# A change to a kernel

A Trainium2 kernel in Tile. Each change is traced through the code before it is run; then its result is given, and at the end why.

## The reference

~~~python
import numpy as np
import jax
import jax.numpy as jnp
def _softmax(x, axis=-1):
    return jax.nn.softmax(x, axis=axis)
def _gelu(x):
    return jax.nn.gelu(x, approximate=True)
def _silu(x):
    return jax.nn.silu(x)
def _sigmoid(x):
    return jax.nn.sigmoid(x)
def _layernorm(x, axis=-1, eps=1e-05):
    m = jnp.mean(x, axis=axis, keepdims=True)
    v = jnp.var(x, axis=axis, keepdims=True)
    return (x - m) / jnp.sqrt(v + eps)
def _scatter_add(tgt, idx, src, axis=0):
    return tgt.at[idx].add(src)
def _segment_sum(src, seg, n):
    return jax.ops.segment_sum(src, seg, n)
kernel_name = 'mk_prb_d1_jaxref_r2_9d93a5'
def setup_inputs(seed: int=0):
    np.random.seed(seed)
    _w = jnp.asarray
    def _L0_attn_setup():
        import jax, jax.numpy as jnp
        import numpy as np
        import math
        BATCH, SEQLEN, DMODEL, NSTATE, DFF = (4, 1024, 512, 16, 2048)
        EPS = 1e-06
        def rmsnorm(x, scale):
            return x * jax.lax.rsqrt(jnp.mean(x * x, axis=-1, keepdims=True) + EPS) * scale
        def ssm_scan(u, A_ssm, B_ssm, C_ssm, D_ssm):
            dt = jnp.exp(jnp.linspace(math.log(0.001), math.log(0.1), NSTATE))
            expA = jnp.exp(A_ssm)
            dA = jnp.exp(-expA * dt)
            dB = B_ssm * (1.0 - dA) / expA
            def step(s, u_t):
                s = s * dA + u_t[..., None] * dB
                y = jnp.einsum('bdn,dn->bd', s, C_ssm)
                return (s, y)
            s0 = jnp.zeros((u.shape[0], DMODEL, NSTATE), dtype=u.dtype)
            _, ys = jax.lax.scan(step, s0, jnp.transpose(u, (1, 0, 2)))
            return jnp.transpose(ys, (1, 0, 2)) + u * D_ssm
        key = jax.random.key(seed)
        ks = jax.random.split(key, 6)
        return {'x': jax.random.normal(ks[0], (BATCH, SEQLEN, DMODEL), jnp.float32), 'A_ssm': jax.random.normal(ks[1], (DMODEL, NSTATE), jnp.float32), 'B_ssm': jax.random.normal(ks[2], (DMODEL, NSTATE), jnp.float32), 'C_ssm': jax.random.normal(ks[3], (DMODEL, NSTATE), jnp.float32), 'D_ssm': jnp.zeros((DMODEL,), jnp.float32), 'scale1': jnp.ones((DMODEL,), jnp.float32), 'scale2': jnp.ones((DMODEL,), jnp.float32), 'w1': jax.random.normal(ks[4], (DMODEL, DFF), jnp.float32) * 0.02, 'b1': jnp.zeros((DFF,), jnp.float32), 'w2': jax.random.normal(ks[5], (DFF, DMODEL), jnp.float32) * 0.02, 'b2': jnp.zeros((DMODEL,), jnp.float32)}
    _L0_attn_in = _L0_attn_setup()
    def _L0_ffn_setup():
        import jax, jax.numpy as jnp
        import numpy as np
        BLOCK = 16
        _GRID = jnp.array([0.0, 0.5, 1.0, 1.5, 2.0, 3.0, 4.0, 6.0], dtype=jnp.float32)
        _MID = jnp.array([0.25, 0.75, 1.25, 1.75, 2.5, 3.5, 5.0], dtype=jnp.float32)
        def fp4_quant_dequant(x):
            shape = x.shape
            xb = x.reshape(shape[:-1] + (shape[-1] // BLOCK, BLOCK))
            scale = jnp.max(jnp.abs(xb), axis=-1, keepdims=True) / 6.0
            scale = jnp.maximum(scale, jnp.float32(1e-12))
            xn = xb / scale
            idx = jnp.searchsorted(_MID, jnp.abs(xn))
            q = _GRID[idx] * jnp.sign(xn) * scale
            return q.reshape(shape)
        def fp4_linear(x, w):
            xq = fp4_quant_dequant(x)
            wq = fp4_quant_dequant(w)
            return jnp.einsum('bsk,nk->bsn', xq, wq)
        key = jax.random.key(seed)
        k1, k2, k3, k4 = jax.random.split(key, 4)
        H, I = (512, 1408)
        x = jax.random.normal(k1, (4, 2048, H), dtype=jnp.float32)
        w_gate = jax.random.normal(k2, (I, H), dtype=jnp.float32) * 0.02
        w_up = jax.random.normal(k3, (I, H), dtype=jnp.float32) * 0.02
        w_down = jax.random.normal(k4, (H, I), dtype=jnp.float32) * 0.02
        return {'x': x, 'w_gate': w_gate, 'w_up': w_up, 'w_down': w_down}
    _L0_ffn_in = _L0_ffn_setup()
    _d = {'L0_attn_x': _L0_attn_in['x'], 'L0_attn_A_ssm': _L0_attn_in['A_ssm'], 'L0_attn_B_ssm': _L0_attn_in['B_ssm'], 'L0_attn_C_ssm': _L0_attn_in['C_ssm'], 'L0_attn_D_ssm': _L0_attn_in['D_ssm'], 'L0_attn_scale1': _L0_attn_in['scale1'], 'L0_attn_scale2': _L0_attn_in['scale2'], 'L0_attn_w1': _L0_attn_in['w1'], 'L0_attn_b1': _L0_attn_in['b1'], 'L0_attn_w2': _L0_attn_in['w2'], 'L0_attn_b2': _L0_attn_in['b2'], 'L0_ffn_w_gate': _L0_ffn_in['w_gate'], 'L0_ffn_w_up': _L0_ffn_in['w_up'], 'L0_ffn_w_down': _L0_ffn_in['w_down']}
    _x0 = _d['L0_attn_x']
    _d['L0_attn_x'] = jax.random.normal(jax.random.fold_in(jax.random.key(seed), 1), (2, 4096, 512), dtype=_x0.dtype)
    del _x0
    return _d
def reference(L0_attn_x, L0_attn_A_ssm, L0_attn_B_ssm, L0_attn_C_ssm, L0_attn_D_ssm, L0_attn_scale1, L0_attn_scale2, L0_attn_w1, L0_attn_b1, L0_attn_w2, L0_attn_b2, L0_ffn_w_gate, L0_ffn_w_up, L0_ffn_w_down):
    def _L0_attn_ref(x, A_ssm, B_ssm, C_ssm, D_ssm, scale1, scale2, w1, b1, w2, b2):
        import jax, jax.numpy as jnp
        import numpy as np
        import math
        BATCH, SEQLEN, DMODEL, NSTATE, DFF = (4, 1024, 512, 16, 2048)
        EPS = 1e-06
        def rmsnorm(x, scale):
            return x * jax.lax.rsqrt(jnp.mean(x * x, axis=-1, keepdims=True) + EPS) * scale
        def ssm_scan(u, A_ssm, B_ssm, C_ssm, D_ssm):
            dt = jnp.exp(jnp.linspace(math.log(0.001), math.log(0.1), NSTATE))
            expA = jnp.exp(A_ssm)
            dA = jnp.exp(-expA * dt)
            dB = B_ssm * (1.0 - dA) / expA
            def step(s, u_t):
                s = s * dA + u_t[..., None] * dB
                y = jnp.einsum('bdn,dn->bd', s, C_ssm)
                return (s, y)
            s0 = jnp.zeros((u.shape[0], DMODEL, NSTATE), dtype=u.dtype)
            _, ys = jax.lax.scan(step, s0, jnp.transpose(u, (1, 0, 2)))
            return jnp.transpose(ys, (1, 0, 2)) + u * D_ssm
        x = x + ssm_scan(rmsnorm(x, scale1), A_ssm, B_ssm, C_ssm, D_ssm)
        h = rmsnorm(x, scale2)
        h = jax.nn.gelu(h @ w1 + b1, approximate=False) @ w2 + b2
        return x + h
    def _L0_ffn_ref(x, w_gate, w_up, w_down):
        import jax, jax.numpy as jnp
        import numpy as np
        BLOCK = 16
        _GRID = jnp.array([0.0, 0.5, 1.0, 1.5, 2.0, 3.0, 4.0, 6.0], dtype=jnp.float32)
        _MID = jnp.array([0.25, 0.75, 1.25, 1.75, 2.5, 3.5, 5.0], dtype=jnp.float32)
        def fp4_quant_dequant(x):
            shape = x.shape
            xb = x.reshape(shape[:-1] + (shape[-1] // BLOCK, BLOCK))
            scale = jnp.max(jnp.abs(xb), axis=-1, keepdims=True) / 6.0
            scale = jnp.maximum(scale, jnp.float32(1e-12))
            xn = xb / scale
            idx = jnp.searchsorted(_MID, jnp.abs(xn))
            q = _GRID[idx] * jnp.sign(xn) * scale
            return q.reshape(shape)
        def fp4_linear(x, w):
            xq = fp4_quant_dequant(x)
            wq = fp4_quant_dequant(w)
            return jnp.einsum('bsk,nk->bsn', xq, wq)
        gate = fp4_linear(x, w_gate)
        y = fp4_linear(x, w_up)
        h = jax.nn.silu(gate) * y
        return fp4_linear(h, w_down)
    x = L0_attn_x
    xn = _layernorm(x, axis=-1)
    x = x + _L0_attn_ref(xn, L0_attn_A_ssm, L0_attn_B_ssm, L0_attn_C_ssm, L0_attn_D_ssm, L0_attn_scale1, L0_attn_scale2, L0_attn_w1, L0_attn_b1, L0_attn_w2, L0_attn_b2) + _L0_ffn_ref(xn, L0_ffn_w_gate, L0_ffn_w_up, L0_ffn_w_down)
    return x
_drawn_inputs = setup_inputs
def setup_inputs(seed=0):
    import zlib
    import numpy as np
    out = dict(_drawn_inputs(seed))
    spreads = {'L0_attn_D_ssm': (0.0, 0.1),
     'L0_attn_scale1': (1.0, 0.2),
     'L0_attn_scale2': (1.0, 0.6),
     'L0_attn_b1': (0.0, 0.318),
     'L0_attn_b2': (0.0, 0.1)}
    factors = {}
    for name, (base, spread) in spreads.items():
        noise = np.random.default_rng([zlib.crc32(name.encode()), seed]).standard_normal(out[name].shape)
        drawn = base * np.exp(spread * noise) if base else spread * noise
        out[name] = jnp.asarray(drawn.astype(out[name].dtype))
    for name, factor in factors.items():
        out[name] = (out[name] * factor).astype(out[name].dtype)
    return out
~~~

## The kernel

This version passes the check below. Parts that the changes do not touch are left out, as marked.

~~~python
# ... lines 1 to 5 stand in the diff
from concourse import bass_utils, mybir
from concourse.masks import make_identity
F16 = mybir.dt.float16
F32 = mybir.dt.float32
I32 = mybir.dt.int32
AF = mybir.ActivationFunctionType
ALU = mybir.AluOpType
AX = mybir.AxisListType
PSUM = bass.MemoryType.PSUM
DRAM = bass.MemoryType.DRAM
P = 128
D = 512
NST = 16
NT = 64
NSEQ = 2
G = 64
def dram_at(ap, offset, pattern):
    return bass.AP(ap.tensor, ap.offset + offset, pattern)
S11 = 2048.0
S14 = 16384.0
MAGIC = 1.5 * 2.0**22
BIAS = 1.0 - 2.0**-22
DFF = 2048
I = 1408
NB = I // 16
KC = D // P
KI = I // P
KF = DFF // P
HMAX = 22.75
RMAX = bass.bass_isa.ReduceOp.max
def pow2_of(nc, out, x):
    nc.vector.tensor_scalar(out.bitcast(I32), x.bitcast(I32), 0x7F800000, None, ALU.bitwise_and)
def scale_pair(nc, pool, m, target, tag, width=1):
    p2 = pool.tile([P, width], F32, name=tag + "_p2")
    nc.vector.tensor_scalar(p2, m, 1e-30, 1e30, ALU.max, ALU.min)
    pow2_of(nc, p2, p2)
    inv = pool.tile([P, width], F32, name=tag + "_inv")
    nc.vector.tensor_scalar(inv, p2, 1.0 / target, None, ALU.mult)
    f = pool.tile([P, width], F32, name=tag + "_f")
    nc.vector.reciprocal(f, inv)
    return f, inv
@contextmanager
def ordered(tc, *engines):
# ... lines 49 to 51 left out
    for eng in engines:
        prev = None
        for i in traced[n0:]:
            if i.engine == eng.engine:
                if prev is not None:
# ... lines 57 to 62 stand in the diff
def ssm(tc, consts, big, x, a_in, b_in, c_in, d_in, s1_in, y_dram, side, start):
# ... lines 64 to 70 stand in the diff
        co = ctx.enter_context(tc.tile_pool(name="sco", bufs=1))
# ... lines 72 to 94 stand in the diff
        mask8 = co.tile([P, 8], F32, name="mask8")
        nc.gpsimd.memset(mask8, 1.0)
        nc.gpsimd.affine_select(out=mask8, in_=mask8, compare_op=ALU.is_ge, fill=0.0, base=0,
                                pattern=[[-NST, 8]], channel_multiplier=1)
        nc.gpsimd.affine_select(out=mask8, in_=mask8, compare_op=ALU.is_ge, fill=0.0, base=NST - 1,
                                pattern=[[NST, 8]], channel_multiplier=-1)
# ... lines 101 to 106 left out
        for i in range(3):
            pair = []
            for h in "hl":
                bd = co.tile([P, 8, NSEQ, CH], F16, name=f"bd{h}{i}")
                nc.gpsimd.memset(bd[:, :, :, 0:1], 0.0)
                pair.append(bd)
            bds.append(pair)
        kds = []
        for i in range(2):
# ... lines 116 to 129 stand in the diff
            gp.tensor_scalar(e, e, 1.0 / k, 1.0, ALU.mult, ALU.add)
        gp.tensor_tensor(e, e, z, ALU.mult)
# ... lines 132 to 154 stand in the diff
            nc.vector.bn_aggr(mv[:, j, :], st)
        def factors(c0, nb, mv):
            sl = slice(c0, c0 + nb)
            nc.gpsimd.tensor_copy(mean[:, sl], mv[:, :nb, 0])
# ... lines 159 to 170 left out
            fu = ln.tile([P, 16], F32, tag="fu", name=f"fu{c0}")
            nc.vector.scalar_tensor_tensor(fu[:, :nb], tt[:, 1, :nb], S11, rr[:, 1, :nb], ALU.mult, ALU.mult)
            nm = ln.tile([P, 16], F32, tag="nm", name=f"nm{c0}")
            nc.vector.scalar_tensor_tensor(nm[:, :nb], mv[:, :nb, 0], -1.0, fu[:, :nb], ALU.mult, ALU.mult)
# ... lines 175 to 181 stand in the diff
            else:
                nc.scalar.activation(ut, bigf[:, :, c, :], AF.Identity, scale=fu[:, j : j + 1],
                                     bias=nm[:, j : j + 1])
            uts[c] = ut
        def put_hi(c):
            last["s"] = nc.scalar.copy(bigh[:, :, c, :, 0], uts[c]).ins
        def put_lo(c):
            eng = nc.vector if c % 8 in (0, 2, 6) else nc.gpsimd
            last[eng] = eng.tensor_tensor(bigh[:, :, c, :, 1], uts.pop(c), bigh[:, :, c, :, 0], ALU.subtract).ins
        batches, c0 = [], 0
        for nb in (2, 4, 8, 12, 12, 12, 8, 6):
# ... lines 193 to 225 left out
        if True:
            fac = None
            for k in range(4):
                fac = run_batch(k, fac)
# ... lines 230 to 245 stand in the diff
            nc.vector.tensor_tensor(mm[:G, :], mm[:G, :], ms, ALU.max)
            nc.gpsimd.partition_all_reduce(mm, mm, channels=P, reduce_op=RMAX)
            fk, ifk = scale_pair(nc, co, mm, S14, "fk")
            iy = co.tile([P, 1], F32, name="iy")
            nc.vector.tensor_scalar(iy, ifk, 1.0 / S11, None, ALU.mult)
# ... lines 251 to 257 stand in the diff
            csT = co.tile([P, G], F32, name="csT")
            for src, dst in ((da, daT), (cb, cbT), (cs2, csT)):
                pt = ps.tile([P, G], F32, tag="pk", name="pt_" + dst.name)
                nc.tensor.transpose(pt, src, ident[:G, :G])
# ... lines 262 to 293 left out
                ph = wk.tile([P, GB, P], F16, tag="ph", name=f"ph{b}")
# ... lines 295 to 326 left out
        stage = ctx.enter_context(tc.tile_pool(name="fst", bufs=1))
# ... lines 328 to 348 left out
            sc = wk.tile([P, NSEQ, CH], F32, tag="sc", name=f"sc{g}")
# ... lines 350 to 371 left out
            py = ps.tile([P, 8, NT], F32, tag="py", name=f"py{g}", bufs=2)
# ... lines 373 to 379 left out
        def stage_q(g, py, bd):
            eh, el = blocks[g // GB][:2]
            i = g % GB
            nc.tensor.matmul(py, eh[:, i, :], bd[0], start=False, stop=False, skip_group_check=True)
            nc.tensor.matmul(py, eh[:, i, :], bd[1], start=False, stop=False, skip_group_check=True)
            nc.tensor.matmul(py, el[:, i, :], bd[0], start=False, stop=True, skip_group_check=True)
# ... lines 386 to 393 stand in the diff
        for g in range(G):
            if g % GB == 2 and g // GB + 1 < NBLK:
                blocks[g // GB + 1] = coef(g // GB + 1)
# ... lines 397 to 399 left out
                vsb = stage_v(g + 1)
            py = stage_t(g, tts[g])
            if g + 1 < G:
# ... lines 403 to 425 stand in the diff
def amax16(nc, out, x):
    nc.vector.tensor_reduce(out, x.rearrange("p (b j) -> p b j", j=16), AX.X, ALU.max,
                            apply_absolute_value=True)
def ffn1_weights(tc, pool, stage, ps, consts, s2_in, w1, b1, w2, b2, W):
    nc = tc.nc
    ident = consts["ident"]
    w1h, w1l, w2h, w2l = W["w1h"], W["w1l"], W["w2h"], W["w2l"]
    s2 = stage.tile([P, KC], F32, name="s2")
# ... lines 434 to 436 left out
    b2b = W["b2b"] = pool.tile([P, D], F32, name="b2b")
    nc.gpsimd.dma_start(b2b, dram_at(b2, 0, [[0, P], [1, D]]))
    b1t = W["b1t"] = pool.tile([P, KF], F32, name="b1t")
# ... lines 440 to 525 stand in the diff
    parts = [(i, k0, min(D, k - k0)) for i in range(n // P) for k0 in range(0, k, D)]
    tot = n // P * k // 16
    am = wk.tile([P, tot], F32, tag="wam", name=tag + "am", bufs=1)
    def blocks(i, k0, kw):
        at = (i * k + k0) // 16
        return slice(at, at + kw // 16)
    for i, k0, kw in parts:
        raw = wk.tile([P, kw], F32, tag="qraw", name=f"{tag}r{i}_{k0}")
# ... lines 534 to 540 left out
    sc = wk.tile([P, tot], F32, tag="wsc", name=tag + "sc", bufs=1)
    block_scales(nc, am, sc, am)
    nc.vector.tensor_scalar(sc, sc, f, None, ALU.mult)
    yield
    for i, k0, kw in parts:
# ... lines 546 to 556 stand in the diff
    nc = tc.nc
    xf = x.rearrange("b s d -> (b s) d")
    mean, rstd, rowi = consts["mean"], consts["rstd"], consts["rowi"]
    GT = 4
    T = GT * P
    with ExitStack() as ctx:
# ... lines 563 to 568 stand in the diff
            amax16(nc, am, xn)
# ... lines 570 to 629 stand in the diff
            for k in range(KC):
                nc.tensor.matmul(z, W["w1h"][:, k, sl], hTh[:, k, :], start=(k == 0), stop=False)
                nc.tensor.matmul(z, W["w1h"][:, k, sl], hTl[:, k, :], start=False, stop=False)
                nc.tensor.matmul(z, W["w1l"][:, k, sl], hTh[:, k, :], start=False, stop=(k == KC - 1))
            ge = wk.tile([P, T], F32, tag="ge", name=f"ge{i}_{f}")
            nc.scalar.activation(ge, z, AF.Gelu, bias=W["b1t"][:, f : f + 1], scale=W["zsc"])
            gh = wk.tile([P, T], F16, tag="gh", name=f"gh{i}_{f}", bufs=3)
            gl = wk.tile([P, T], F16, tag="gl", name=f"gl{i}_{f}", bufs=3)
            nc.vector.tensor_scalar(gh, ge, W["cg"][:, f : f + 1], None, ALU.mult)
# ... lines 639 to 657 stand in the diff
                    os = [po.tile([P, D], F32, tag=f"o{j}", name=f"o{i}_{j}") for j in range(GT)]
                gh, gl = gq.pop((i, f))
                for j in range(GT):
                    js = slice(j * P, (j + 1) * P)
                    nc.tensor.matmul(os[j], gh[:, js], W["w2h"][:, f, :], start=(f == 0), stop=False)
# ... lines 663 to 674 stand in the diff
    NW = 352
# ... lines 676 to 685 stand in the diff
        pd = ctx.enter_context(tc.tile_pool(name="qpd", bufs=2, space=PSUM))
        def xload(c):
            xT = wk.tile([P, 2, KC, P], F16, tag="xT", name=f"qxT{c}", bufs=3)
            nc.sync.dma_start(xT.rearrange("p h k t -> p (h k t)"), xq_dram[c])
            return xT[:, 0], xT[:, 1]
        def gateup(c, xh, xl):
            h = hs[c % 2]
            am = wk.tile([P, NB], F32, tag="ham", name=f"ham{c}")
# ... lines 694 to 707 left out
        def hquant(c, h, am):
            sc = wk.tile([P, NB], F32, tag="hsc", name=f"hsc{c}")
# ... lines 710 to 717 left out
            nc.vector.tensor_scalar(sc, sc, f, None, ALU.mult)
            un = wk.tile([P, 1], F32, tag="hun", name=f"hun{c}")
            nc.vector.tensor_tensor(un, m, Q["id"], ALU.mult)
# ... lines 721 to 727 stand in the diff
        def down(c, hth, htl, un):
            rt = wk.tile([P, D], F32, tag="rt", name=f"rt{c}")
            nc.sync.dma_start(rt, r_dram[c * P : (c + 1) * P, :])
# ... lines 731 to 740 left out
        for c in range(NT + 1):
            if c < NT:
                h, am = gateup(c, *xq.pop(c))
# ... lines 744 to 748 left out
def whole(tc, x, a_in, b_in, c_in, d_in, s1, s2, w1, b1, w2, b2, wg, wu, wd, out):
    nc = tc.nc
    with ExitStack() as ctx:
        cp = ctx.enter_context(tc.tile_pool(name="cp", bufs=1))
# ... lines 753 to 763 stand in the diff
        half = big.bitcast(F16)
        BLK = 2 * NT * P
        def view(at, k, n):
            return half[:, at : at + k * n].rearrange("p (k n) -> p k n", k=k)
        W = dict(w2h=view(0, KF, D), w2l=view(BLK // 2, KF, D),
                 w1h=view(BLK, KC, DFF), w1l=view(BLK + BLK // 2, KC, DFF))
# ... lines 770 to 776 left out
        W["free"] = 0
        work = []
# ... lines 779 to 785 stand in the diff
        def put_gu(h, l):
            def put(i, k0, kn, hi, lo):
                nc.sync.dma_start_transpose(h[:, :, i * P : (i + 1) * P], hi)
# ... lines 789 to 797 left out
        def bg():
            wk = wkp[0]
            yield from fp4_weight(tc, cp, wk, wg, put_gu(Q["gh"], Q["gl"]), "ig", Q)
            yield from fp4_weight(tc, cp, wk, wu, put_gu(Q["uh"], Q["ul"]), "iu", Q)
            for n in ("ig", "iu"):
                nc.vector.tensor_scalar(Q[n], Q[n], 1.0 / S11, None, ALU.mult)
# ... lines 804 to 812 stand in the diff
            raise AssertionError("FP4 weights not done")
        fp4(tc, consts, Q, big, xq_dram, r_dram, out)
# ... lines 815 to 818 left out
def kernel(**inputs):
# ... lines 820 to 826 left out
    for name in _INS:
        a = _np.ascontiguousarray(inputs[name])
        arrays[f"in_{name}_dram"] = a
        args.append(nc.dram_tensor(f"in_{name}_dram", a.shape, _mybir.dt.from_np(a.dtype), kind="ExternalInput").ap())
    for i, (shape, dtype) in enumerate(_OUTS):
        dt = _mybir.dt.from_np(_np.dtype(dtype))
        args.append(nc.dram_tensor(f"out_{i}_dram", shape, dt, kind="ExternalOutput").ap())
# ... lines 834 to 838 left out
~~~

## The check

Each version is built for the chip and then run in the instruction-level simulator with its race detector on. The run must end, and the outputs must be finite and agree with the reference within bounds. A version can fail by a data race, a semaphore race, a deadlock, NaN or inf, wrong values, a read of memory that it has not written, or a refusal by the build. The simulator fills memory that was never written with NaN and refuses most reads of bytes that still belong to an earlier tile. Tile gives a tile its slot at its first write; tiles of one tag take their slots in the order in which the code first writes them, while other ready work may be reordered; a deadlock over slots is found when the kernel is built. The race detector takes semaphore waits and drains, with what follows from them, as order. Queue order serves between TensorE's matmuls and transposes, except in the row-tile case below; on another engine it does not order a compute instruction's write after an earlier compute instruction's read, whatever the distance. It also counts as data races, when nothing orders them, two engines on one PSUM bank and 32-partition quadrant, reads included; two matmuls from different row tiles of one tiling mode into one bank and quadrant; and two Pool instructions in which different Q7 cores both read or both write the same 16 partitions, the cores being counted from each operand's start partition. A wait on an engine's compute instruction covers its earlier compute instructions. Most reads of SBUF or PSUM bytes last written under another tensor's name are refused, padding included.

## Change 1, to the kernel above

~~~diff
--- before.py
+++ after.py
@@ -1,5 +1,6 @@
 import math
 from contextlib import ExitStack, contextmanager
+from itertools import chain
 import numpy as np
 import concourse.bass as bass
 import concourse.tile as tile
@@ -57,6 +58,8 @@
                     tc.add_manual_dep(i, prev.name, mybir.DependencyInfo(
                         mybir.DependencyClass.NoSync, mybir.DependencyReason.DATA), reason="order")
                 prev = i
+def put_y(eng, y_dram, bigf, j, q):
+    eng.dma_start(y_dram[q].rearrange("(c p) (j d) -> p j c d", p=P, d=P)[:, j], bigf[:, j, 4 * q : 4 * q + 4, :])
 GB = 8
 NBLK = G // GB
 CH = NT // NSEQ
@@ -64,7 +67,6 @@
     nc = tc.nc
     ident = consts["ident"]
     xv = x.rearrange("b s d -> (b s) d").rearrange("(c p) (j d) -> p j c d", p=P, d=P)
-    yv = y_dram.rearrange("(c p) (j d) -> p j c d", p=P, d=P)
     bigf = big.rearrange("p (j c d) -> p j c d", j=KC, c=NT)
     bigh = big.bitcast(F16).rearrange("p (j c d h) -> p j c d h", j=KC, c=NT, h=2)
     with ExitStack() as ctx:
@@ -72,23 +74,25 @@
         wk = ctx.enter_context(tc.tile_pool(name="swk", bufs=2))
         ps = ctx.enter_context(tc.tile_pool(name="sps", bufs=1, space=PSUM))
         dr = ctx.enter_context(tc.tile_pool(name="sdr", bufs=1, space=DRAM))
-        a_t = co.tile([G, P], F32, name="a_t")
-        b_t = co.tile([G, P], F32, name="b_t")
-        c_t = co.tile([G, P], F32, name="c_t")
-        s1_t = co.tile([G, 8], F32, name="s1_t")
-        d_t = co.tile([G, 8], F32, name="d_t")
+        lnx = ExitStack()
+        ln = lnx.enter_context(tc.tile_pool(name="lnp", bufs=2))
+        a_t = ln.tile([G, P], F32, name="a_t", bufs=1)
+        b_t = ln.tile([G, P], F32, name="b_t", bufs=1)
+        c_t = ln.tile([G, P], F32, name="c_t", bufs=1)
+        s1_t = ln.tile([G, 8], F32, name="s1_t", bufs=1)
+        d_t = ln.tile([G, 8], F32, name="d_t", bufs=1)
         nc.gpsimd.dma_start(a_t, a_in.rearrange("(g c) n -> g (c n)", c=8))
         nc.gpsimd.dma_start(b_t, b_in.rearrange("(g c) n -> g (c n)", c=8))
         nc.gpsimd.dma_start(c_t, c_in.rearrange("(g c) n -> g (c n)", c=8))
         nc.gpsimd.dma_start(s1_t, s1_in.rearrange("(g c) -> g c", c=8))
         nc.gpsimd.dma_start(d_t, d_in.rearrange("(g c) -> g c", c=8))
-        s1row = co.tile([1, D], F32, name="s1row")
+        s1row = ln.tile([1, D], F32, name="s1row", bufs=1)
         drow = co.tile([1, D], F32, name="drow")
         nc.gpsimd.dma_start(s1row, s1_in.rearrange("(o d) -> o d", o=1))
         nc.gpsimd.dma_start(drow, d_in.rearrange("(o d) -> o d", o=1))
         for c in range(NT):
             nc.sync.dma_start(bigf[:, :, c, :], xv[:, :, c, :])
-        dt_t = co.tile([G, 8, NST], F32, name="dt_t")
+        dt_t = ln.tile([G, 8, NST], F32, name="dt_t", bufs=1)
         lin = np.linspace(np.float32(math.log(0.001)), np.float32(math.log(0.1)), NST, dtype=np.float32)
         for n in range(NST):
             nc.gpsimd.memset(dt_t[:, :, n : n + 1], float(np.exp(lin[n])))
@@ -116,14 +120,14 @@
             kd = co.tile([GB * 8, 2 * P, 2], F16, name=f"kd{i}")
             nc.gpsimd.memset(kd[:, P:, :], 0.0)
             kds.append(kd)
-        ea = co.tile([G, P], F32, name="ea")
+        ea = ln.tile([G, P], F32, name="ea", bufs=1)
         nc.scalar.activation(ea, a_t, AF.Exp)
-        z = co.tile([G, P], F32, name="z")
+        z = ln.tile([G, P], F32, name="z", bufs=1)
         gp = nc.gpsimd
         gp.tensor_tensor(z, ea, dt_t.rearrange("g c n -> g (c n)"), ALU.mult)
         nc.vector.tensor_scalar(z, z, 128.0, -1.0 / 256.0, ALU.min, ALU.mult)
-        e = co.tile([G, P], F32, name="e")
-        e2 = co.tile([G, P], F32, name="e2")
+        e = ln.tile([G, P], F32, name="e", bufs=1)
+        e2 = ln.tile([G, P], F32, name="e2", bufs=1)
         gp.tensor_scalar(e, z, 1.0 / 9.0, 1.0, ALU.mult, ALU.add)
         for k in range(8, 1, -1):
             gp.tensor_tensor(e, e, z, ALU.mult)
@@ -132,23 +136,21 @@
         for k in range(8):
             gp.tensor_scalar(e2, e, 1.0, 2.0, ALU.mult, ALU.add)
             gp.tensor_tensor(e, e, e2, ALU.mult)
-        da = co.tile([G, P], F32, name="da")
+        da = ln.tile([G, P], F32, name="da", bufs=1)
         gp.tensor_scalar(da, e, 1.0, 1.0, ALU.mult, ALU.add)
-        rea = co.tile([G, P], F32, name="rea")
+        rea = ln.tile([G, P], F32, name="rea", bufs=1)
         nc.vector.reciprocal(rea, ea)
-        cs = co.tile([G, P], F32, name="cs")
+        cs = ln.tile([G, P], F32, name="cs", bufs=1)
         gp.tensor_tensor(
             cs.rearrange("g (c n) -> g c n", n=NST), c_t.rearrange("g (c n) -> g c n", n=NST),
             s1_t.unsqueeze(2).to_broadcast([G, 8, NST]), ALU.mult,
         )
         gp.tensor_tensor(cs, cs, b_t, ALU.mult)
         gp.tensor_tensor(cs, cs, rea, ALU.mult)
-        cb = co.tile([G, P], F32, name="cb")
+        cb = ln.tile([G, P], F32, name="cb", bufs=1)
         gp.tensor_scalar(cb, da, -1.0, 1.0, ALU.mult, ALU.add)
         gp.tensor_tensor(cb, cb, cs, ALU.mult)
         mean, rstd = consts["mean"], consts["rstd"]
-        lnx = ExitStack()
-        ln = lnx.enter_context(tc.tile_pool(name="lnp", bufs=2))
         def bn(c, mv, j):
             st = ln.tile([P, 6], F32, tag="st", name=f"st{c}", bufs=4)
             nc.vector.bn_stats(st, bigf[:, :, c, :])
@@ -175,7 +177,7 @@
             return fu, nm
         uts, last = {}, {}
         def put_u(c, fu, nm, j):
-            ut = ln.tile([P, KC, P], F32, tag="ut", name=f"ut{c}", bufs=7)
+            ut = ln.tile([P, KC, P], F32, tag="ut", name=f"ut{c}", bufs=6)
             if c % 8 in (1, 3, 5):
                 nc.vector.tensor_scalar(ut, bigf[:, :, c, :], mean[:, c : c + 1], fu[:, j : j + 1],
                                         ALU.subtract, ALU.mult)
@@ -230,16 +232,16 @@
             behind = ExitStack()
             behind.enter_context(tc.issue_after(last[nc.vector]))
             behind.enter_context(tc.issue_after(last["s"]))
-            kb = co.tile([G, 8], F32, name="kb")
+            kb = ln.tile([G, 8], F32, name="kb", bufs=1)
             nc.vector.tensor_reduce(kb, cb.rearrange("g (c n) -> g c n", n=NST), AX.X, ALU.add,
                                     apply_absolute_value=True)
             nc.vector.tensor_tensor(d_t, d_t, s1_t, ALU.mult)
-            da8 = co.tile([G, 8], F32, name="da8")
+            da8 = ln.tile([G, 8], F32, name="da8", bufs=1)
             nc.scalar.activation(da8, d_t, AF.Abs)
             nc.vector.tensor_tensor(kb, kb, da8, ALU.add)
             mm = co.tile([P, 1], F32, name="mm")
             nc.vector.memset(mm, 0.0)
-            ms = co.tile([G, 1], F32, name="msb")
+            ms = ln.tile([G, 1], F32, name="msb", bufs=1)
             nc.vector.tensor_reduce(ms, cs, AX.X, ALU.max, apply_absolute_value=True)
             nc.vector.tensor_scalar(ms, ms, HMAX / 8.0, None, ALU.mult)
             nc.vector.tensor_reduce(mm[:G, :], kb, AX.X, ALU.max)
@@ -251,7 +253,7 @@
             nc.vector.tensor_scalar(cb, cb, fk[:G, :], None, ALU.mult)
             nc.vector.tensor_tensor(drow, drow, s1row, ALU.mult)
             nc.vector.tensor_scalar(drow, drow, fk[:1, :], S14, ALU.mult, ALU.mult)
-            cs2 = co.tile([G, P], F32, name="cs2")
+            cs2 = ln.tile([G, P], F32, name="cs2", bufs=1)
             nc.vector.scalar_tensor_tensor(cs2, cb, 2.0**-28, da, ALU.mult, ALU.mult)
             daT = co.tile([P, G], F32, name="daT")
             cbT = co.tile([P, G], F32, name="cbT")
@@ -386,8 +388,8 @@
             d = 8 * g
             nc.scalar.activation(bigf[:, d // P, :, d % P : d % P + 8], py.rearrange("p j c -> p c j"), AF.Copy,
                                  scale=iy)
-        def write_y(j, q):
-            nc.scalar.dma_start(yv[:, j, 4 * q : 4 * q + 4, :], bigf[:, j, 4 * q : 4 * q + 4, :])
+        def write_y(eng, j, q):
+            put_y(eng, y_dram, bigf, j, q)
         vsb = stage_v(0)
         bd = stage_s(0, vsb)
         tts = [load_t(0), load_t(1)]
@@ -403,23 +405,23 @@
                 bd2 = stage_s(g + 1, vsb)
             stage_q(g, py, bd)
             bd = bd2
-            if g >= 16:
-                write_y(g // 16 - 1, g % 16)
+            if 16 <= g < 50:
+                write_y(nc.scalar, g // 16 - 1, g % 16)
             side(g)
-        for q in range(16):
-            write_y(KC - 1, q)
+        for q in range(2):
+            write_y(nc.scalar, KC - 1, q)
         side(G)
 def block_scales(nc, amax, sc, inv):
     nc.vector.tensor_scalar(sc, amax, 1.0 / 6.0, 1e-12, ALU.mult, ALU.max)
     nc.vector.reciprocal(inv, sc)
     nc.vector.tensor_scalar(inv, inv, BIAS, None, ALU.mult)
-def quant(nc, x, v, a, t, inv, sc, hi, lo, nb):
+def quant(nc, x, v, a, inv, sc, hi, lo, nb):
     def b3(ap):
         return ap.rearrange("p (b j) -> p b j", j=16)
     nc.vector.tensor_tensor(b3(v), b3(x), inv.unsqueeze(2).to_broadcast([P, nb, 16]), ALU.mult)
     nc.scalar.activation(a, v, AF.Abs, scale=2.0**22)
-    nc.vector.scalar_tensor_tensor(t, a, MAGIC, v, ALU.max, ALU.add)
-    nc.vector.scalar_tensor_tensor(v, a, MAGIC, t, ALU.max, ALU.subtract, reverse1=True)
+    nc.vector.scalar_tensor_tensor(v, a, MAGIC, v, ALU.max, ALU.add)
+    nc.vector.scalar_tensor_tensor(v, a, MAGIC, v, ALU.max, ALU.subtract, reverse1=True)
     nc.vector.tensor_tensor(b3(v), b3(v), sc.unsqueeze(2).to_broadcast([P, nb, 16]), ALU.mult)
     nc.scalar.copy(hi, v)
     nc.vector.tensor_tensor(lo, v, hi, ALU.subtract)
@@ -440,86 +442,108 @@
     pb = ps.tile([P, KF], F32, tag="wps", name="pb")
     nc.tensor.transpose(pb, b1r, ident[:KF, :KF])
     nc.vector.tensor_copy(b1t, pb)
-    mx = stage.tile([P, KC], F32, name="w1mx")
-    pn = ps.tile([P, KF], F32, tag="wps", name="pn")
-    ones = stage.tile([P, 1], mybir.dt.bfloat16, name="ones")
-    nc.vector.memset(ones, 1.0)
-    HW = DFF // 2
-    def pieces(name, src, use):
+    ones = stage.tile([P, P], F32, name="onesr")
+    nc.gpsimd.memset(ones, 1.0)
+    s2a = stage.tile([P, KC], F32, name="s2a")
+    nc.scalar.activation(s2a, s2, AF.Abs)
+    ew = stage.tile([P, KF], F32, name="ew")
+    iew = stage.tile([P, KF], F32, name="iew")
+    fd = stage.tile([P, KC], F32, name="fd")
+    ifd = stage.tile([P, KC], F32, name="ifd")
+    def row_factor(m, f, inv):
+        nc.vector.tensor_scalar(inv, m, 1e-30, 1e30, ALU.max, ALU.min)
+        pow2_of(nc, inv, inv)
+        nc.vector.tensor_scalar(inv, inv, 1.0 / S14, None, ALU.mult)
+        nc.vector.reciprocal(f, inv)
+    def pieces(name, src, n, use):
         def load(q):
-            raw = stage.tile([P, HW], F32, tag="raw", name=f"{name}{q}", bufs=2)
+            raw = stage.tile([P, DFF], F32, tag="raw", name=f"{name}{q}", bufs=2)
             nc.sync.dma_start(raw, src(q))
             return raw
         nxt = load(0)
-        for q in range(8):
+        for q in range(n):
             raw = nxt
-            if q < 7:
+            yield
+            if q + 1 < n:
                 nxt = load(q + 1)
+            yield from use(q, raw)
+    def w2_piece(q):
+        return w2[4 * q * P : (4 * q + 4) * P, :].rearrange("(f p) d -> p f d", p=P)
+    def w2_split(q, raw):
+        fs = slice(4 * q, 4 * q + 4)
+        m = stage.tile([P, 4], F32, tag="m", name=f"w2m{q}")
+        nc.vector.tensor_reduce(m, raw.rearrange("p (f d) -> p f d", d=D), AX.X, ALU.max, apply_absolute_value=True)
+        row_factor(m, ew[:, fs], iew[:, fs])
+        yield
+        for j in range(4):
+            f, r = 4 * q + j, raw[:, j * D : (j + 1) * D]
+            nc.scalar.activation(w2h[:, f, :], r, AF.Copy, scale=ew[:, f : f + 1])
+            nc.vector.scalar_tensor_tensor(w2l[:, f, :], r, ew[:, f : f + 1], w2h[:, f, :], ALU.mult, ALU.subtract)
+            if j == 1:
+                yield
+        yield
+    pn = ps.tile([P, KF], F32, tag="wps", name="pn")
+    def w1_split(k, raw):
+        m = stage.tile([P, 1], F32, tag="m1", name=f"w1m{k}")
+        nc.vector.tensor_reduce(m, raw, AX.X, ALU.max, apply_absolute_value=True)
+        nc.vector.tensor_tensor(m, m, s2a[:, k : k + 1], ALU.mult)
+        ks = slice(k, k + 1)
+        row_factor(m, fd[:, ks], ifd[:, ks])
+        sf = stage.tile([P, 1], F32, tag="sf", name=f"sf{k}")
+        nc.vector.tensor_tensor(sf, s2[:, ks], fd[:, ks], ALU.mult)
+        yield
+        nc.scalar.activation(w1h[:, k, :], raw, AF.Copy, scale=sf)
+        for h in range(2):
+            cs = slice(h * (DFF // 2), (h + 1) * (DFF // 2))
+            nc.vector.scalar_tensor_tensor(w1l[:, k, cs], raw[:, cs], sf, w1h[:, k, cs], ALU.mult, ALU.subtract)
             yield
-            use(q, raw)
-    def w1_piece(q):
-        return w1[q // 2 * P : (q // 2 + 1) * P, q % 2 * HW : (q % 2 + 1) * HW]
-    def w2_piece(q):
-        return w2[2 * q * P : (2 * q + 2) * P, :].rearrange("(f p) d -> p f d", p=P)
-    mxq = stage.tile([P, 8], F32, name="mxq")
-    def w1_size(q, raw):
-        k, f0 = q // 2, q % 2 * (KF // 2)
-        nc.vector.tensor_reduce(mxq[:, q : q + 1], raw, AX.X, ALU.max, apply_absolute_value=True)
-        sq = stage.tile([P, HW], mybir.dt.bfloat16, tag="sq", name=f"w1sq{q}")
-        nc.scalar.activation(sq, raw, AF.Square, scale=s2[:, k : k + 1])
-        for f in range(KF // 2):
-            nc.tensor.matmul(pn[:, f0 + f : f0 + f + 1], sq[:, f * P : (f + 1) * P], ones,
-                             start=(f == 0 and q == 0), stop=(f == KF // 2 - 1 and q == 7),
+        sq = stage.tile([P, DFF], mybir.dt.bfloat16, tag="sq", name=f"w1sq{k}")
+        nc.scalar.activation(sq, raw, AF.Square, scale=s2[:, ks])
+        for f in range(KF):
+            nc.tensor.matmul(pn[:, f : f + 1], sq[:, f * P : (f + 1) * P], W["one16"],
+                             start=(f == 0 and k == 0), stop=(f == KF - 1 and k == KC - 1),
                              skip_group_check=True)
-    yield from pieces("w1r", w1_piece, w1_size)
-    nc.vector.tensor_reduce(mx, mxq.rearrange("p (k h) -> p k h", h=2), AX.X, ALU.max)
-    s2a = stage.tile([P, KC], F32, name="s2a")
-    nc.scalar.activation(s2a, s2, AF.Abs)
-    nc.vector.tensor_tensor(mx, mx, s2a, ALU.mult)
-    m1 = stage.tile([P, 1], F32, name="m1")
-    nc.vector.tensor_reduce(m1, mx, AX.X, ALU.max)
+        yield
+    W["one16"] = stage.tile([P, 1], mybir.dt.bfloat16, name="one16")
+    nc.vector.memset(W["one16"], 1.0)
+    while W["free"] < 1:
+        yield
+    yield from pieces("w2r", w2_piece, KF // 4, w2_split)
+    while W["free"] < 2:
+        yield
+    yield from pieces("w1r", lambda k: w1[k * P : (k + 1) * P, :], KC, w1_split)
+    m1 = stage.tile([P, 1], F32, name="mx1")
+    nc.vector.tensor_reduce(m1, ifd, AX.X, ALU.max)
     nc.gpsimd.partition_all_reduce(m1, m1, channels=P, reduce_op=RMAX)
-    f1, i1 = scale_pair(nc, pool, m1, S14, "f1")
-    s2f = stage.tile([P, KC], F32, name="s2f")
-    nc.vector.tensor_scalar(s2f, s2, f1, None, ALU.mult)
     zsc = W["zsc"] = pool.tile([P, 1], F32, name="zsc")
-    nc.vector.tensor_scalar(zsc, i1, 1.0 / S11, None, ALU.mult)
+    nc.vector.tensor_scalar(zsc, m1, 1.0 / S11, None, ALU.mult)
+    nc.vector.reciprocal(m1, m1)
+    nc.vector.tensor_scalar(ifd, ifd, m1, None, ALU.mult)
+    hfb = W["hfb"] = pool.tile([P, D], F32, name="hfb")
+    ph = ps.tile([P, D], F32, tag="wps", name="phf")
+    dg = stage.tile([P, P], F32, name="dg")
+    for k in range(KC):
+        nc.vector.tensor_scalar(dg, ident, ifd[:, k : k + 1], None, ALU.mult)
+        nc.tensor.matmul(ph[:, k * P : (k + 1) * P], ones, dg, start=(k == 0), stop=(k == KC - 1),
+                         skip_group_check=True)
+    nc.vector.tensor_copy(hfb, ph)
     bound = stage.tile([P, KF], F32, name="bound")
     nc.scalar.activation(bound, pn, AF.Sqrt)
     b1a = stage.tile([P, KF], F32, name="b1a")
     nc.scalar.activation(b1a, b1t, AF.Abs)
     nc.vector.scalar_tensor_tensor(bound, bound, 1.02 * HMAX, b1a, ALU.mult, ALU.add)
-    cg, ci = scale_pair(nc, pool, bound, S14, "cg", KF)
-    W["cg"] = cg
-    mx2 = stage.tile([P, KF], F32, name="mx2")
-    yield
-    def w2_size(q, raw):
-        nc.vector.tensor_reduce(mx2[:, 2 * q : 2 * q + 2], raw.rearrange("p (f d) -> p f d", d=D), AX.X, ALU.max,
-                                apply_absolute_value=True)
-    yield from pieces("w2r", w2_piece, w2_size)
-    nc.vector.tensor_tensor(mx2, mx2, ci, ALU.mult)
-    m2 = stage.tile([P, 1], F32, name="m2")
-    nc.vector.tensor_reduce(m2, mx2, AX.X, ALU.max)
+    cg = stage.tile([P, KF], F32, name="cg0")
+    ci = stage.tile([P, KF], F32, name="ci")
+    row_factor(bound, cg, ci)
+    nc.vector.tensor_tensor(ci, ci, iew, ALU.mult)
+    m2 = stage.tile([P, 1], F32, name="mx2")
+    nc.vector.tensor_reduce(m2, ci, AX.X, ALU.max)
     nc.gpsimd.partition_all_reduce(m2, m2, channels=P, reduce_op=RMAX)
-    f2, i2 = scale_pair(nc, pool, m2, S14, "f2")
-    W["i2"] = i2
-    cif = stage.tile([P, KF], F32, name="cif")
-    nc.vector.tensor_scalar(cif, ci, f2, None, ALU.mult)
-    while W["free"] < 1:
-        yield
-    def w2_split(q, raw):
-        for j in range(2):
-            f, r = 2 * q + j, raw[:, j * D : (j + 1) * D]
-            nc.scalar.activation(w2h[:, f, :], r, AF.Copy, scale=cif[:, f : f + 1])
-            nc.vector.scalar_tensor_tensor(w2l[:, f, :], r, cif[:, f : f + 1], w2h[:, f, :], ALU.mult, ALU.subtract)
-    def w1_split(q, raw):
-        k, cs = q // 2, slice(q % 2 * HW, (q % 2 + 1) * HW)
-        nc.scalar.activation(w1h[:, k, cs], raw, AF.Copy, scale=s2f[:, k : k + 1])
-        nc.vector.scalar_tensor_tensor(w1l[:, k, cs], raw, s2f[:, k : k + 1], w1h[:, k, cs], ALU.mult, ALU.subtract)
-    yield from pieces("w2s", w2_piece, w2_split)
-    while W["free"] < 2:
-        yield
-    yield from pieces("w1s", w1_piece, w1_split)
+    i2 = W["i2"] = pool.tile([P, 1], F32, name="i2")
+    nc.vector.tensor_copy(i2, m2)
+    nc.vector.reciprocal(m2, m2)
+    cgw = W["cg"] = pool.tile([P, KF], F32, name="cgw")
+    nc.vector.tensor_scalar(cgw, iew, m2, None, ALU.mult)
 def fp4_weight(tc, pool, wk, w, put, tag, Q):
     nc = tc.nc
     n, k = w.shape
@@ -546,11 +570,10 @@
         v = wk.tile([P, kw], F32, tag="qraw", name=f"{tag}v{i}_{k0}")
         nc.sync.dma_start(v, w[i * P : (i + 1) * P, k0 : k0 + kw])
         a = wk.tile([P, kw], F32, tag="xa", name=f"{tag}a{i}_{k0}", bufs=1)
-        t = wk.tile([P, kw], F32, tag="xtt", name=f"{tag}t{i}_{k0}", bufs=1)
         hi = wk.tile([P, kw], F16, tag="hi", name=f"{tag}h{i}_{k0}")
         lo = wk.tile([P, kw], F16, tag="lo", name=f"{tag}l{i}_{k0}")
         bs = blocks(i, k0, kw)
-        quant(nc, v, v, a, t, am[:, bs], sc[:, bs], hi, lo, kw // 16)
+        quant(nc, v, v, a, am[:, bs], sc[:, bs], hi, lo, kw // 16)
         put(i, k0 // P, kw // P, hi, lo)
         yield
 def ffn1(tc, consts, W, x, y_dram, r_dram, xq_dram, side):
@@ -563,6 +586,14 @@
         wk = ctx.enter_context(tc.tile_pool(name="fwk", bufs=2))
         pz = ctx.enter_context(tc.tile_pool(name="fpz", bufs=3, space=PSUM))
         po = ctx.enter_context(tc.tile_pool(name="fpo", bufs=1, space=PSUM))
+        def xload(c):
+            xt = wk.tile([P, D], F32, tag="xt", name=f"xt{c}")
+            nc.sync.dma_start(xt, xf[c * P : (c + 1) * P, :])
+            return xt
+        def normalise(c, xt):
+            xn = wk.tile([P, D], F32, tag="xn", name=f"xn{c}")
+            nc.vector.tensor_scalar(xn, xt, mean[:, c : c + 1], rstd[:, c : c + 1], ALU.subtract, ALU.mult)
+            return xn
         def xquant(c, xn):
             nb = D // 16
             am = wk.tile([P, nb], F32, tag="xam", name=f"xam{c}")
@@ -570,60 +601,80 @@
             sc = wk.tile([P, nb], F32, tag="xsc", name=f"xsc{c}")
             block_scales(nc, am, sc, am)
             nc.vector.tensor_scalar(sc, sc, S11, None, ALU.mult)
+            yield
             a = wk.tile([P, D], F32, tag="xa", name=f"xa{c}", bufs=1)
-            t = wk.tile([P, D], F32, tag="xtt", name=f"xtt{c}", bufs=1)
             hi = wk.tile([P, D], F16, tag="hi", name=f"xhi{c}")
             lo = wk.tile([P, D], F16, tag="lo", name=f"xlo{c}")
-            quant(nc, xn, xn, a, t, am, sc, hi, lo, nb)
+            quant(nc, xn, xn, a, am, sc, hi, lo, nb)
             xT = wk.tile([P, 2, KC, P], F16, tag="xT", name=f"xT{c}")
             nc.sync.dma_start_transpose(xT[:, 0], hi)
             nc.sync.dma_start_transpose(xT[:, 1], lo)
             nc.gpsimd.dma_start(xq_dram[c], xT.rearrange("p h k t -> p (h k t)"))
-        def prep(i):
+            yield
+        def prep_pair(i, h, hTh, hTl, rs, keep):
+            ms = wk.tile([P, 2], F32, tag="ms", name=f"ms{i}_{h}")
+            aa = []
+            for j in range(2):
+                c = i * GT + 2 * h + j
+                xt = xload(c)
+                at = wk.tile([P, D], F32, tag="at", name=f"at{c}", bufs=2 * GT)
+                nc.gpsimd.indirect_dma_start(
+                    at, None, y_dram[c // 4], bass.IndirectOffsetOnAxis(rowi[:, c % 4 : c % 4 + 1], 0))
+                aa.append((c, at, xt))
+            yield
+            for j in range(2):
+                c, at, xt = aa[j]
+                xn = normalise(c, xt)
+                nc.vector.tensor_tensor(at, xn, at, ALU.add)
+                junk = wk.tile([P, D], F16, tag="hi", name=f"junk{c}")
+                nc.scalar.activation(junk, at, AF.Square, accum_out=ms[:, j : j + 1])
+                nc.gpsimd.tensor_tensor(xt, xt, W["b2b"], ALU.add)
+                ah = wk.tile([P, D], F32, tag="ah", name=f"ah{c}")
+                nc.vector.tensor_tensor(ah, at, W["hfb"], ALU.mult)
+                nc.gpsimd.tensor_tensor(at, at, xt, ALU.add)
+                rs.append(at)
+                keep.append((c, xn))
+                aa[j] = (c, ah)
+            yield
+            nc.vector.tensor_scalar(ms, ms, 1.0 / D, 1e-6, ALU.mult, ALU.add)
+            g = wk.tile([P, 2], F32, tag="g", name=f"g{i}_{h}")
+            nc.vector.tensor_scalar(g.bitcast(I32), ms.bitcast(I32), 1, None, ALU.logical_shift_right)
+            nc.vector.tensor_scalar(g.bitcast(I32), g.bitcast(I32), -1, 0x5F3759DF, ALU.mult, ALU.add)
+            t = wk.tile([P, 2], F32, tag="gt", name=f"gt{i}_{h}")
+            for it in range(4):
+                nc.vector.tensor_tensor(t, g, g, ALU.mult)
+                nc.vector.tensor_tensor(t, t, ms, ALU.mult)
+                nc.vector.tensor_scalar(t, t, -0.5, 1.5, ALU.mult, ALU.add)
+                nc.vector.tensor_tensor(g, g, t, ALU.mult)
+            nc.vector.tensor_scalar(g, g, S11, None, ALU.mult)
+            for j in range(2):
+                c, ah = aa[j]
+                js = slice((2 * h + j) * P, (2 * h + j + 1) * P)
+                hi = wk.tile([P, D], F16, tag="hi", name=f"hi{c}")
+                lo = wk.tile([P, D], F16, tag="lo", name=f"lo{c}")
+                nc.scalar.activation(hi, ah, AF.Copy, scale=g[:, j : j + 1])
+                nc.vector.scalar_tensor_tensor(lo, ah, g[:, j : j + 1], hi, ALU.mult, ALU.subtract)
+                nc.sync.dma_start_transpose(hTh[:, :, js], hi)
+                nc.sync.dma_start_transpose(hTl[:, :, js], lo)
+            yield
+        def prep(i, out):
             hTh = wk.tile([P, KC, T], F16, tag="hTh", name=f"hTh{i}")
             hTl = wk.tile([P, KC, T], F16, tag="hTl", name=f"hTl{i}")
             rs = []
+            out.append((hTh, hTl, rs))
+            if i == 0:
+                for h in range(GT // 2):
+                    yield from prep_pair(i, h, hTh, hTl, rs, [])
+                return
             for h in range(GT // 2):
-                ms = wk.tile([P, 2], F32, tag="ms", name=f"ms{i}_{h}")
-                aa = []
-                for j in range(2):
-                    c = i * GT + 2 * h + j
-                    xt = wk.tile([P, D], F32, tag="xt", name=f"xt{c}", bufs=3)
-                    at = wk.tile([P, D], F32, tag="at", name=f"at{c}", bufs=2 * GT)
-                    nc.sync.dma_start(xt, xf[c * P : (c + 1) * P, :])
-                    nc.gpsimd.indirect_dma_start(at, None, y_dram, bass.IndirectOffsetOnAxis(rowi[:, c : c + 1], 0))
-                    xn = wk.tile([P, D], F32, tag="xn", name=f"xn{c}")
-                    nc.vector.tensor_scalar(xn, xt, mean[:, c : c + 1], rstd[:, c : c + 1], ALU.subtract, ALU.mult)
-                    nc.vector.tensor_tensor(at, xn, at, ALU.add)
-                    junk = wk.tile([P, D], F16, tag="hi", name=f"junk{c}")
-                    nc.scalar.activation(junk, at, AF.Square, accum_out=ms[:, j : j + 1])
-                    nc.gpsimd.tensor_tensor(xt, xt, W["b2b"], ALU.add)
-                    rs.append(at)
-                    aa.append((c, at, xn, xt))
-                nc.vector.tensor_scalar(ms, ms, 1.0 / D, 1e-6, ALU.mult, ALU.add)
-                g = wk.tile([P, 2], F32, tag="g", name=f"g{i}_{h}")
-                nc.vector.tensor_scalar(g.bitcast(I32), ms.bitcast(I32), 1, None, ALU.logical_shift_right)
-                nc.vector.tensor_scalar(g.bitcast(I32), g.bitcast(I32), -1, 0x5F3759DF, ALU.mult, ALU.add)
-                t = wk.tile([P, 2], F32, tag="gt", name=f"gt{i}_{h}")
-                for it in range(4):
-                    nc.vector.tensor_tensor(t, g, g, ALU.mult)
-                    nc.vector.tensor_tensor(t, t, ms, ALU.mult)
-                    nc.vector.tensor_scalar(t, t, -0.5, 1.5, ALU.mult, ALU.add)
-                    nc.vector.tensor_tensor(g, g, t, ALU.mult)
-                nc.vector.tensor_scalar(g, g, S11, None, ALU.mult)
-                for j in range(2):
-                    c, at, xn, xt = aa[j]
-                    js = slice((2 * h + j) * P, (2 * h + j + 1) * P)
-                    hi = wk.tile([P, D], F16, tag="hi", name=f"hi{c}")
-                    lo = wk.tile([P, D], F16, tag="lo", name=f"lo{c}")
-                    nc.scalar.activation(hi, at, AF.Copy, scale=g[:, j : j + 1])
-                    nc.vector.scalar_tensor_tensor(lo, at, g[:, j : j + 1], hi, ALU.mult, ALU.subtract)
-                    nc.sync.dma_start_transpose(hTh[:, :, js], hi)
-                    nc.sync.dma_start_transpose(hTl[:, :, js], lo)
-                    nc.gpsimd.tensor_tensor(at, at, xt, ALU.add)
-                for c, at, xn, xt in aa:
-                    xquant(c, xn)
-            return hTh, hTl, rs
+                keep = []
+                yield from prep_pair(i, h, hTh, hTl, rs, keep)
+                for c, xn in keep:
+                    yield from xquant(c, xn)
+        def first_quants():
+            for c in range(GT):
+                xn = normalise(c, xload(c))
+                yield from xquant(c, xn)
         def zchunk(i, f, hTh, hTl):
             z = pz.tile([P, T], F32, tag="z", name=f"z{i}_{f}")
             sl = slice(f * P, (f + 1) * P)
@@ -639,19 +690,24 @@
             nc.vector.scalar_tensor_tensor(gl, ge, W["cg"][:, f : f + 1], gh, ALU.mult, ALU.subtract)
             return gh, gl
         ng = NT // GT
-        nxt = prep(0)
+        preps = []
+        for _ in prep(0, preps):
+            pass
         seq = [(i, f) for i in range(ng) for f in range(KF)]
         LAG = 2
         gq = {}
-        st = {}
+        ahead = first_quants()
         for s in range(len(seq) + LAG):
             if s < len(seq):
                 i, f = seq[s]
+                gq[(i, f)] = zchunk(i, f, *preps[i][:2])
                 if f == 0:
-                    st[i] = nxt
-                gq[(i, f)] = zchunk(i, f, st[i][0], st[i][1])
-                if f == 0 and i + 1 < ng:
-                    nxt = prep(i + 1)
+                    for _ in ahead if i else ():
+                        pass
+                    nxt = prep(i + 1, preps) if i + 1 < ng else iter(())
+                    ahead = chain(ahead, nxt) if i == 0 else nxt
+                for _ in range(2 if i == 0 and f % 2 else 1):
+                    next(ahead, None)
             if s >= LAG:
                 i, f = seq[s - LAG]
                 if f == 0:
@@ -663,12 +719,12 @@
                     nc.tensor.matmul(os[j], gh[:, js], W["w2l"][:, f, :], start=False, stop=False)
                     nc.tensor.matmul(os[j], gl[:, js], W["w2h"][:, f, :], start=False, stop=(f == KF - 1))
                 if f == KF - 1:
-                    rs = st.pop(i)[2]
+                    rs = preps[i][2]
                     for j in range(GT):
                         c = i * GT + j
                         nc.vector.scalar_tensor_tensor(rs[j], os[j], W["i2"], rs[j], ALU.mult, ALU.add)
                         nc.gpsimd.dma_start(r_dram[c * P : (c + 1) * P, :], rs[j])
-                side(wk)
+                side(s, wk)
 def fp4(tc, consts, Q, big, xq_dram, r_dram, out):
     nc = tc.nc
     of = out.rearrange("b s d -> (b s) d")
@@ -676,10 +732,9 @@
     NN = I // NW
     hs = [big[:, k * I : (k + 1) * I] for k in range(2)]
     avs = [big[:, (2 + k) * I : (3 + k) * I] for k in range(2)]
-    tvs = [big[:, (4 + k) * I : (5 + k) * I] for k in range(2)]
     bh = big.bitcast(F16)
-    pairs = [[bh[:, (12 + 2 * k + j) * I : (13 + 2 * k + j) * I] for j in range(2)] for k in range(2)]
-    assert 16 * I <= NT * D
+    pairs = [[bh[:, (8 + 2 * k + j) * I : (9 + 2 * k + j) * I] for j in range(2)] for k in range(2)]
+    assert 12 * I <= NT * D
     with ExitStack() as ctx:
         wk = ctx.enter_context(tc.tile_pool(name="qwk", bufs=2))
         pg = ctx.enter_context(tc.tile_pool(name="qpg", bufs=3, space=PSUM))
@@ -721,7 +776,7 @@
             hth = wk.tile([P, KI, P], F16, tag="hth", name=f"hth{c}")
             htl = wk.tile([P, KI, P], F16, tag="htl", name=f"htl{c}")
             hi, lo = pairs[c % 2]
-            quant(nc, h, h, avs[c % 2], tvs[c % 2], am, sc, hi, lo, NB)
+            quant(nc, h, h, avs[c % 2], am, sc, hi, lo, NB)
             nc.sync.dma_start_transpose(hth, hi)
             nc.sync.dma_start_transpose(htl, lo)
             return hth, htl, un
@@ -753,11 +808,11 @@
         dr = ctx.enter_context(tc.tile_pool(name="dr", bufs=1, space=DRAM))
         ident = cp.tile([P, P], F32, name="ident")
         make_identity(nc, ident)
-        rowi = cp.tile([P, NT], I32, name="rowi")
-        nc.gpsimd.iota(rowi, pattern=[[P, NT]], base=P - 1, channel_multiplier=-1)
+        rowi = cp.tile([P, 4], I32, name="rowi")
+        nc.gpsimd.iota(rowi, pattern=[[P, 4]], base=P - 1, channel_multiplier=-1)
         consts = dict(ident=ident, rowi=rowi,
                       mean=cp.tile([P, NT], F32, name="mean"), rstd=cp.tile([P, NT], F32, name="rstd"))
-        y_dram = dr.tile([NT * P, D], F32, name="y_dram")
+        y_dram = [dr.tile([4 * P, D], F32, name=f"y{q}") for q in range(NT // 4)]
         r_dram = dr.tile([NT * P, D], F32, name="r_dram")
         xq_dram = dr.tile([NT, P, 2 * KC * P], F16, name="xq_dram")
         big = cp.tile([P, NT * D], F32, name="big")
@@ -779,7 +834,7 @@
         def start1(stage, ps):
             work.append(ffn1_weights(tc, cp, stage, ps, consts, s2, w1, b1, w2, b2, W))
         def side1(g):
-            W["free"] = (g >= 33) + (g >= 49)
+            W["free"] = (g >= 32) + (g >= 48)
             for _ in range(1 if g < G else 99):
                 next(work[0], None)
         ssm(tc, consts, big, x, a_in, b_in, c_in, d_in, s1, y_dram, side1, start1)
@@ -804,9 +859,15 @@
             yield from fp4_weight(tc, cp, wk, wd, put_d, "id", Q)
         gen = bg()
         wkp = []
-        def side2(wk):
-            wkp.append(wk)
-            if len(wkp) >= 16:
+        bigf = big.rearrange("p (j c d) -> p j c d", j=KC, c=NT)
+        def side2(s, wk):
+            if not wkp:
+                wkp.append(wk)
+            if s < 14:
+                q = s + 2
+                for j in (2, 3):
+                    put_y(nc.gpsimd, y_dram, bigf, j, q)
+            elif s >= 24 and s % 3:
                 next(gen, None)
         ffn1(tc, consts, W, x, y_dram, r_dram, xq_dram, side2)
         for _ in gen:
~~~

### Trace

1. Hunks in diff order.
- `chain` import; new `put_y`; `yv` removed.
- Setup tiles (`a_t`, `ea`, `da`, `cb`, `kb`, `cs2`, `s1row` and others) move from `co` to `ln` with `bufs=1`; `lnx` opens earlier; `ut` 7 to 6 buffers.
- `write_y` runs for 16 <= g < 50, then two more.
- `quant` loses `t`.
- `ffn1_weights`: row factors per weight row, one load per weight, new `hfb`, `phf` in tag `wps`, `raw` now [P, 2048].
- `ffn1`: `prep` becomes generators; new `ah`; `xt` 3 to 2 buffers; `xtt` gone.
- `fp4`: `tvs` gone, `pairs` move down.
- `whole`: `rowi` [P, 4], sixteen y tiles, `free` at 32 and 48, `side2(s, wk)`.

2. Is every y element written once? In the loop, g=16..31 gives j=0, q=0..15; g=32..47 gives j=1; g=48, 49 give j=2, q=0, 1. The tail gives j=3, q=0, 1. `side2` for s=0..13 gives q=2..15 with j=2, 3. All 64 (j, q) pairs occur once. In `put_y`, `y_dram[q]` is [512, 512], viewed as p, j, c, d with c=4; the source `bigf[:, j, 4q:4q+4, :]` is [P, 4, 128]. The shapes match.

3. Is y read before it is written? The gather reads `y_dram[c // 4]`, and group i has c=4i..4i+3, so it reads tile i. `prep(0)` reads tile 0, complete in `ssm`. `prep(1)` starts during s=0..15 and reads tile 1, also complete. `prep(2)` starts at s=16; tile 2 was emitted at s=0. `prep(15)` starts at s=224; tile 15 was emitted at s=13. Index values are 127-p+128*(c%4), at most 511, inside 512 rows. Closed.

4. Does anything overwrite `big` before the late stores? One j block is 8192 fp32, or 16384 halves, equal to `BLK`. `w2h`, `w2l` fill block 0 and `w1h`, `w1l` block 1. At g=32 all j=0 stores (g=16..31) precede `side(32)`; at g=48 all j=1 stores precede `side(48)`. The late stores read blocks 2 and 3. The placement of `Q` is in left-out lines, but `bg` first runs at s=25, after s=13, and Tile orders writes to one tile after its traced reads. Closed.

5. Does `bg` finish? Steps are s>=24 with s%3 nonzero, s up to 257: 156 calls. The gate has 11 parts, up 11, down 12. With one yield per part in each of two loops and one between, the total is about 71. Lines 534 to 540 are not visible, but the margin is a factor of two.

6. Scale algebra for w1. `sf = s2*fd`, so `w1h + w1l = w1*s2*fd`. `m1` is the maximum of `ifd`, `hfb = ifd/m1`, and `hi = at*hfb*g` with `g` carrying S11. The product is S11/m1 times the wanted sum; `zsc = m1/S11` undoes it. `hfb <= 1`, so `hi` stays below 22.75*2048 = 46592, inside fp16. For w2: `w2h = w2*ew`, `cgw = iew/m2`, `i2 = m2`, which cancels; `ci*iew <= m2` bounds `gh` by 2*16384. All factors are powers of two.

7. `hfb` broadcast: `dg = ident*ifd[:, k]`, and ones.T @ dg gives `ifd[n, k]` on every partition at columns k*128+n. Only k=0 has `start`; the Trainium skill (PSUM page) says that clears the whole bank's bits, so later columns overwrite. 512 fp32 is one bank. The same rule serves `pn`: start at f=0, k=0 only, later columns overwrite at k=0 and add at k=1..3. Correct.

8. `phf` shares tag `wps` with `pn`, yet `nc.scalar.activation(bound, pn, AF.Sqrt)` is written after the `phf` matmuls. If the tag has one buffer, does this deadlock? The first `phf` write waits for the release of `pn`, which waits for Sqrt. Sqrt needs only `pn`'s matmuls and `bound`; nothing on ScalarE in front of it needs `phf`, since `hfb` is copied by VectorE. Other ready work may move ahead, so Sqrt runs, `pn` frees, and `phf` proceeds. Closed.

9. Weight steps: w2 takes 4 pieces of 4 yields, w1 4 pieces of 5. Those unfinished at g=63 drain in the 99 calls at g=G. `hfb`, `i2` and `cgw` therefore exist before `ffn1`. `raw` alternates two slots; `load(q+1)` follows the use of piece q-1.

10. `prep` progress. Group 0 makes 8*1 + 8*2 = 24 calls. `first_quants` yields 8 times; `prep(1)` yields 2*(3+4)=14, sum 22, so `preps[1]` is full before `zchunk(1, 0)`. Later groups make 16 calls for 14 yields. `first_quants` and the `keep` loops cover all 64 chunks of `xq_dram`.

11. Slots. `xt`, `xn`, `ah` each hold one pair of two; `xn` is used by `xquant` before the next pair. `hi`, `lo`, `xa` are used within one generator step, so `bg` cannot interleave inside. `at` has 8: `prep(i+1)` at s=16i wants slots that group i-1 frees at s=16i+1. That freeing depends on neither the new gathers nor group i+1, so it can run ahead. Closed.

12. In-place `quant`: each output element of `v` replaces the element read at the same address; `a` is intact. Both inputs start at partition 0. In `prep_pair`, Square and `ah` read `at` before the Pool add rewrites it; Tile orders that.

13. Space. In `ffn1`, `ah` adds 4096 bytes, `xtt` and one `xt` free 4096; `hfb` adds 2048 and `rowi` returns 224. In `ssm`, `raw` and `sq` add 10240, `onesr` and `dg` 1024, while `co` loses about 8800. With `hfb` the growth there is about 4 KiB. The total cannot be formed, as `swk` and parts of `cp` and `co` are left out. Where `lnx` closes is also left out; `ln` is still open through the `cs2` tile.

14. `fp4`: `avs` end at 4I fp32 = 8I halves; `pairs` cover 8I..12I halves. No overlap.

15. Weighing: no printed line gives a fault. The riskiest new access is the gather from y tiles stored late, closed by `q = s + 2` against `prep(2)` at s=16. What remains is unseen space. The forecast is a pass.

Verdict before the run: it passes the check (chance of passing: 82 in 100).

### Result

The version produced NaN or inf.

~~~text
NonfiniteError: y2_71 has 32768 nan elements, 50% of the runs that the gather moves
~~~

## Trying a fix

The message counts 32768 NaN elements in `y2_71`, 50% of what the gather moves. One gather moves 128 rows of 512, 65536 elements, so half of every row is missing: columns 256 to 511, `j` = 2 and 3 of tile 2. The change gives those to `side2` at `s` = 0, since `q = s + 2`. But `side(s, wk)` is indented under `if s >= LAG:` with `LAG = 2`, so `side2` first runs at `s` = 2, with `q` = 4. Tiles 2 and 3 never get these halves; `prep(2)`, created at `s` = 16, gathers tile 2 first. The old `side2` counted its own calls, which hid the indentation. A repair must call `side2` at every step; moving the call out keeps both step thresholds. The `side(g)` call in `ssm` stands unconditionally in its loop.

~~~diff
--- before.py
+++ after.py
@@ -725,5 +725,5 @@
                         nc.vector.scalar_tensor_tensor(rs[j], os[j], W["i2"], rs[j], ALU.mult, ALU.add)
                         nc.gpsimd.dma_start(r_dram[c * P : (c + 1) * P, :], rs[j])
-                side(s, wk)
+            side(s, wk)
 def fp4(tc, consts, Q, big, xq_dram, r_dram, out):
     nc = tc.nc
~~~

The steps 0 to 13 now all reach `side2`, so `q` runs from 2 to 15 and all 64 pairs of `j` and `q` are stored; tile 2 is stored at step 0, ahead of the gathers from step 16. The added four stores take no new slot and no space, and `bg` keeps its 156 calls. The build already succeeded. What remains is a race or a value error that the NaN hid, which no printed line shows. A pass is likely. Chance of passing: 85 in 100.

The patched version passed the check.

The pass confirms the cause: with the call at loop level, `q` = 2 and 3 are stored for `j` = 2 and 3. This cures the fault and drops nothing of the change: the four missing stores are added, the thresholds in `side2` stay, and the calls of `bg` are the same. Calling `side2` at every step is not the only repair, as the try says it must be: with the call left under `if s >= LAG:`, `if s < 16:` and `q = s` would store the same pairs at steps 2 to 15, before the gathers from step 16. No other printed call needs mending. The patched version was not run on a chip.

## Why change 1 failed

A step threshold inside a callback holds only for the steps at which its caller runs. Before the change the guard `if s >= LAG:` left no store out: `ssm` itself stored all 64 pairs, and `side2` only advanced weight work. A chip would be harmed too: by the code no DMA writes those DRAM bytes, so the gather would feed whatever they held into the residual and the norm. The NaN fill itself belongs to the simulator.

The trace in hindsight. Step 2 went wrong: "`side2` for s=0..13 gives q=2..15 with j=2, 3." It took the condition `if s < 14:` inside `side2` as the range of s, without checking where the caller stands. Running the first trip by hand, s=0 with `LAG = 2`, would have shown no call. The true count in the failing version is 60 pairs, so "All 64 (j, q) pairs occur once" in the same step is false there too.

Step 3 repeats the error: "tile 2 was emitted at s=0" is false there. Its remark on tile 15 at s=13 stands. Step 15 named the right access, the gather from late-stored tiles, but closed it with `q = s + 2`, which was never evaluated for q=2 or q=3; its "no printed line gives a fault" is therefore false. Step 5's 156 calls stand, since s>=24 lies beyond the guard. In the patched version the sentences quoted from steps 2 and 3 become true.

To carry over. When a callback begins to use the loop counter to choose its work, find the condition its call stands under and list the trips on which it runs; work given only to a skipped trip, as here while the pipeline fills, is never done.
